# A change to a kernel

A Trainium2 kernel in raw Bass. Each change is traced through the code before it is run; then its result is given, and at the end why.

## The inputs

From the reference program:

~~~python
kernel_name = 'mk_adj_preln_d4_adj_r2_f3cd3f'
~~~

The reference program's inputs, by name, type and shape:

~~~text
x: float32 [2048, 512]
adj: float32 [2048, 2048]
L0_gnn_W_seq: float32 [512, 512]
L0_gnn_a1: float32 [32]
L0_gnn_a2: float32 [32]
L0_gnn_W_out: float32 [512, 512]
L0_gnn_b_out: float32 [512]
L1_gnn_W1: float32 [512, 64]
L1_gnn_W2: float32 [64, 64]
L1_gnn_W3: float32 [512, 64]
L1_gnn_U1_0: float32 [512, 512]
L1_gnn_U1_1: float32 [512, 512]
L1_gnn_U2_0: float32 [512, 512]
L1_gnn_U2_1: float32 [512, 512]
L1_gnn_gamma: float32 [512]
L1_gnn_beta: float32 [512]
L2_gnn_W: float32 [8, 512, 64]
L2_gnn_a1: float32 [8, 64]
L2_gnn_a2: float32 [8, 64]
L2_gnn_W1: float32 [256, 512]
L2_gnn_b1: float32 [256]
L2_gnn_W2: float32 [128, 256]
L2_gnn_b2: float32 [128]
L2_gnn_W3: float32 [256, 128]
L2_gnn_b3: float32 [256]
L2_gnn_W4: float32 [512, 256]
L2_gnn_b4: float32 [512]
L3_gnn_W_q: float32 [512, 512]
L3_gnn_b_q: float32 [512]
L3_gnn_W_k: float32 [512, 512]
L3_gnn_b_k: float32 [512]
L3_gnn_W_v: float32 [512, 512]
L3_gnn_b_v: float32 [512]
~~~

## The kernel

This version passes the check below. Parts that the changes do not touch are left out, as marked.

~~~python
from contextlib import ExitStack
import numpy as np
import concourse.bass as bass
from concourse import mybir
F32 = mybir.dt.float32
BF16 = mybir.dt.bfloat16
ALU = mybir.AluOpType
ACT = mybir.ActivationFunctionType
AX = mybir.AxisListType
N = 2048
D = 512
P = 128
NT = N // P
KC = D // P
PARTS = 3
EPS = 1e-5
class Link:
    def __init__(self, eng, sem, base=0):
        self.eng, self.sem, self.base, self.k = eng, sem, base, 0
    def __call__(self, ins):
        self.k += 1
        ins.then_inc(self.sem, 1)
        self.eng.wait_ge(self.sem, self.base + self.k)
def cols(t, width):
    return bass.ds(t * width, width)
class Program:
# ... lines 27 to 40 left out
    def sb(self, name, shape, dt=F32):
        return self.ctx.enter_context(self.nc.sbuf_tensor(f"{name}_{self.n}", shape, dt))
    def ps(self, name, shape, dt=F32):
        return self.ctx.enter_context(self.nc.psum_tensor(f"{name}_{self.n}", shape, dt))
    def sem(self, name):
        sem = self.nc.alloc_semaphore(f"{name}_{self.n}")
        if not name.rstrip("01").endswith("stored"):
            self.sems.append(sem)
        return sem
    def passed(self, eng):
        eng.sem_inc(self.ticks, 1)
# ... lines 52 to 69 left out
def transpose_adjacency(pr, c, adj, adjT_dram):
    nc = pr.nc
    adjT = c["adjT"]
    with pr.stage():
# ... lines 74 to 78 left out
        turn_done = pr.sem("turn_done")
        kept = pr.sem("kept")
# ... lines 81 to 126 left out
def norm_and_turn(pr, c, x_dram, h_dram=None):
# ... lines 128 to 137 left out
    x_loaded = [pr.sem(f"x_loaded{u}") for u in range(2)]
    mv_done, std_done, h_done = pr.sem("mv_done"), pr.sem("std_done"), pr.sem("h_done")
    turn_done, hT_done = pr.sem("turn_done"), pr.sem("hT_done")
    order = pr.sem("order")
# ... lines 142 to 149 left out
        link = Link(dve, order, (2 * i + u) * 4)
# ... lines 151 to 171 left out
            ins = nc.tensor.transpose(turned[:, k, :], h[u][:, k * P:(k + 1) * P], c["id32"][:])
# ... lines 173 to 180 left out
def heads_project(pr, c, x_dram, w, a1, a2, seq_dram, scores, H, DH):
    nc = pr.nc
    with pr.stage():
# ... lines 184 to 189 left out
        w_loaded, a_loaded = pr.sem("w_loaded"), pr.sem("a_loaded")
        proj_done, seq_done, scored = pr.sem("proj_done"), pr.sem("seq_done"), pr.sem("scored")
        stored = [pr.sem(f"stored{u}") for u in range(2)]
        order = pr.sem("order_scores")
# ... lines 194 to 232 left out
            pe.sem_inc(f["turn_done"], 2)
# ... lines 234 to 258 left out
def heads_factors(pr, c, scores, fac, arow_dram, H):
    nc = pr.nc
    with pr.stage():
# ... lines 262 to 266 left out
        order, top_done, all_done = pr.sem("order"), pr.sem("top_done"), pr.sem("all_done")
        turn_done, rows_done, stored = pr.sem("turn_done"), pr.sem("rows_done"), pr.sem("stored")
# ... lines 269 to 289 left out
                ins = nc.tensor.transpose(turned[:, t, :], scores[:, 0, t, :], c["id32"][:])
# ... lines 291 to 305 left out
def heads_attend(pr, c, fac, seq_dram, arow_dram, hid_dram, H, DH, g, HG):
    nc = pr.nc
    adjT = c["adjT"]
    W = DH + 1
# ... lines 310 to 313 left out
    with pr.stage():
# ... lines 315 to 317 left out
        with pr.nc.sbuf_tensor(f"split0_{pr.n}", [P, HG, 2, W], F32) as r0, \
# ... lines 319 to 323 left out
            order, hi_done, split_done = pr.sem("order"), pr.sem("hi_done"), pr.sem("split_done")
# ... lines 325 to 397 left out
        S = pr.sb("S", [P, NT, 2, W])
# ... lines 399 to 404 left out
        order = pr.sem("order_mix")
# ... lines 406 to 478 left out
def tile_loads(pr, sp_loads):
    def run(eng, freed):
        for u in range(2):
            for buf, src, sem in sp_loads:
                eng.dma_start(buf[u][:], src(u)).then_inc(sem[u], 16)
        with eng.Fori(1, NT // 2) as i:
            for u in range(2):
                for s in freed:
                    eng.wait_ge(s, 2 * i + u + 1)
                for buf, src, sem in sp_loads:
                    eng.dma_start(buf[u][:], src(2 * i + u)).then_inc(sem[u], 16)
    return run
def heads_out(pr, c, hid_dram, x_dram, out_dram, w, brow):
    nc = pr.nc
    with pr.stage():
# ... lines 494 to 498 left out
        w_loaded = pr.sem("w_loaded")
        hid_loaded, x_loaded, stored = ([pr.sem(f"{n}{u}") for u in range(2)] for n in ("hid_loaded", "x_loaded", "stored"))
        turn_done, hT_done, prod_done, low_done, e_done, out_done, order = (
            pr.sem(n) for n in ("turn_done", "hT_done", "prod_done", "low_done", "e_done", "out_done", "order"))
        block = pr.block()
        @block.sync
        def _(sp):
            sp.dma_start(wsb[:], w.rearrange("(k p) n -> p k n", p=P)).then_inc(w_loaded, 16)
            sp.dma_start(bsb[:], brow.broadcast_to([P, D])).then_inc(w_loaded, 16)
# ... lines 508 to 518 left out
        def _(pe):
            pe.sem_inc(turn_done, 2)
            pe.sem_inc(prod_done, 2)
            pe.wait_ge(w_loaded, 32)
# ... lines 523 to 528 left out
                        ins = nc.tensor.transpose(turned[:, k, :], hid[u][:, k * P:(k + 1) * P], c["id32"][:])
# ... lines 530 to 536 left out
        def _(act):
            act.sem_inc(hT_done, 2)
            act.sem_inc(e_done, 2)
            with act.Fori(0, NT // 2) as i:
                for u in range(2):
# ... lines 542 to 544 left out
                    nc.scalar.copy(hT[u][:], turned[:]).then_inc(hT_done, 1)
                    act.wait_ge(low_done, t + 3)
                    nc.scalar.activation(e[u][:], low[u][:], ACT.Exp).then_inc(e_done, 1)
        @block.vector
        def _(dve):
            dve.sem_inc(low_done, 2)
            dve.sem_inc(out_done, 2)
            dve.wait_ge(w_loaded, 32)
            with dve.Fori(0, NT // 2) as i:
                for u in range(2):
# ... lines 555 to 564 left out
                    dve.wait_ge(x_loaded[u], 16 * i + 16)
                    nc.vector.tensor_tensor(y[u][:], y[u][:], x[u][:], ALU.add).then_inc(out_done, 1)
def features_keys(pr, c, x_dram, h_dram, w1, w2, w3, QW, K):
    nc = pr.nc
    with pr.stage():
        f = norm_and_turn(pr, c, x_dram)
        w1s, w3s, w2s = pr.sb("w1", [P, KC, 64]), pr.sb("w3", [P, KC, 64]), pr.sb("w2", [64, 64])
# ... lines 572 to 574 left out
        w_loaded = pr.sem("w_loaded")
        stored = [pr.sem(f"stored{u}") for u in range(2)]
        kq_done, q_done, qw_done, copied = (pr.sem(n) for n in ("kq_done", "q_done", "qw_done", "copied"))
        block = pr.block()
        @block.sync
        def _(sp):
            sp.dma_start(w1s[:], w1.rearrange("(k p) n -> p k n", p=P)).then_inc(w_loaded, 16)
            sp.dma_start(w3s[:], w3.rearrange("(k p) n -> p k n", p=P)).then_inc(w_loaded, 16)
            sp.dma_start(w2s[:], w2).then_inc(w_loaded, 16)
# ... lines 584 to 599 left out
        def _(pe):
            pe.sem_inc(f["turn_done"], 2)
            pe.sem_inc(kq_done, 2)
            pe.wait_ge(w_loaded, 48)
            with pe.Fori(0, NT // 2) as i:
                for u in range(2):
# ... lines 606 to 608 left out
                    pe.wait_ge(copied, t)
# ... lines 610 to 613 left out
                    ins.then_inc(kq_done, 1)
                    pe.wait_ge(q_done, t + 1)
                    pr.passed(pe)
                    nc.tensor.matmul(qw[:], w2s[:], qT[:], start=True, stop=True).then_inc(qw_done, 1)
        @block.scalar
        def _(act):
            act.sem_inc(f["hT_done"], 2)
            with act.Fori(0, NT // 2) as i:
                for u in range(2):
                    t = 2 * i + u
                    f["act_std"](act, i, u)
                    f["act_hT"](act, i, u, kq_done)
                    act.wait_ge(kq_done, t + 3)
                    nc.scalar.copy(qT[:], kq[:, 1, :]).then_inc(q_done, 1)
                    nc.scalar.copy(K[:, cols(t, P)], kq[:, 0, :])
                    act.wait_ge(qw_done, t + 1)
                    nc.scalar.copy(QW[:, cols(t, P)], qw[:]).then_inc(copied, 1)
def walk(pr, c, s, xf_dram, xf_new, z_dram, z_new, u1):
    nc = pr.nc
    adjT = c["adjT"]
    with pr.stage():
        XP = pr.sb("XP", [P, NT, PARTS, D], BF16)
        with nc.sbuf_tensor(f"rest0_{pr.n}", [P, D], F32) as r0, nc.sbuf_tensor(f"rest1_{pr.n}", [P, D], F32) as r1:
            rest = [r0, r1]
            loaded = [pr.sem(f"loaded{u}") for u in range(2)]
            order, cast_done, split_done = pr.sem("order"), pr.sem("cast_done"), pr.sem("split_done")
            with nc.Block() as block:
# ... lines 641 to 644 left out
                def _(dve):
                    with dve.Fori(0, NT // 2) as i:
                        for u in range(2):
                            t = 2 * i + u
                            dve.wait_ge(loaded[u], 16 * i + 16)
                            for p in range(1, PARTS):
                                dve.wait_ge(cast_done, t * (PARTS - 1) + p)
                                nc.vector.tensor_tensor(rest[u][:], rest[u][:], XP[:, t, p - 1, :], ALU.subtract) \
                                    .then_inc(order, 1)
                @block.scalar
                def _(act):
                    act.sem_inc(split_done, 2)
                    with act.Fori(0, NT // 2) as i:
                        for u in range(2):
                            t = 2 * i + u
                            act.wait_ge(loaded[u], 16 * i + 16)
                            for p in range(PARTS):
                                if p:
                                    act.wait_ge(order, t * (PARTS - 1) + p)
                                nc.scalar.copy(XP[:, t, p, :], rest[u][:]) \
                                    .then_inc(cast_done if p < PARTS - 1 else split_done, 1)
        usb = pr.sb("u1", [P, KC, D])
        xf, z, new, zo = ([pr.sb(f"{n}{u}", [P, D]) for u in range(2)] for n in ("xf", "z", "new", "zo"))
        nT = [pr.sb(f"nT{u}", [P, KC, P]) for u in range(2)]
        inv = [pr.sb(f"inv{u}", [P, 1]) for u in range(2)]
# ... lines 670 to 674 left out
        xf_loaded, z_loaded, n_stored, z_stored = ([pr.sem(f"{n}{u}") for u in range(2)]
                                                   for n in ("xf_loaded", "z_loaded", "n_stored", "z_stored"))
        acc_done, new_done, turn_done, nT_done, prod_done, z_done, order = (
            pr.sem(n) for n in ("acc_done", "new_done", "turn_done", "nT_done", "prod_done", "z_done", "order_walk"))
        block = pr.block()
        @block.sync
        def _(sp):
            sp.dma_start(usb[:], u1.rearrange("(k p) n -> p k n", p=P)).then_inc(u_loaded, 16)
            tile_loads(pr, [(xf, lambda t: xf_dram[cols(t, P), :], xf_loaded),
                            (z, lambda t: z_dram[cols(t, P), :], z_loaded)])(sp, [new_done, z_done])
        @block.gpsimd
        def _(pool):
            with pool.Fori(0, NT // 2) as i:
                for u in range(2):
                    t = 2 * i + u
                    pool.wait_ge(new_done, t + 3)
                    pool.dma_start(xf_new[cols(t, P), :], new[u][:]).then_inc(n_stored[u], 16)
                    pool.wait_ge(z_done, t + 3)
                    pr.passed(pool)
                    pool.dma_start(z_new[cols(t, P), :], zo[u][:]).then_inc(z_stored[u], 16)
            for u in range(2):
                pool.wait_ge(n_stored[u], 16 * (NT // 2))
                pool.wait_ge(z_stored[u], 16 * (NT // 2))
        @block.tensor
        def _(pe):
            def product(t, u):
                pe.wait_ge(new_done, t + 1)
# ... lines 702 to 708 left out
            def project(t, u):
                pe.wait_ge(new_done, t + 3)
                pe.wait_ge(nT_done, t + 2)
                for k in range(KC):
                    ins = nc.tensor.transpose(turned[:, k, :], new[u][:, k * P:(k + 1) * P], c["id32"][:])
                ins.then_inc(turn_done, 1)
                pe.wait_ge(nT_done, t + 3)
                pe.wait_ge(z_done, t + 2)
                for k in range(KC):
                    ins = nc.tensor.matmul(prod[:], nT[u][:, k, :], usb[:, k, :], start=(k == 0), stop=(k == KC - 1))
                ins.then_inc(prod_done, 1)
            pe.sem_inc(turn_done, 2)
            pe.sem_inc(prod_done, 2)
            pe.wait_ge(u_loaded, 16)
            product(0, 0)
            with pe.Fori(0, NT // 2 - 1) as i:
                for u in range(2):
                    product(2 * i + u + 1, 1 - u)
                    project(2 * i + u, u)
            product(NT - 1, 1)
            project(NT - 2, 0)
            project(NT - 1, 1)
        @block.scalar
        def _(act):
            act.sem_inc(nT_done, 2)
            with act.Fori(0, NT // 2) as i:
                for u in range(2):
                    t = 2 * i + u
                    act.wait_ge(turn_done, t + 3)
                    act.wait_ge(prod_done, t + 1)
                    nc.scalar.copy(nT[u][:], turned[:]).then_inc(nT_done, 1)
        @block.vector
        def _(dve):
            dve.sem_inc(new_done, 2)
            dve.sem_inc(z_done, 2)
            with dve.Fori(0, NT // 2) as i:
                for u in range(2):
                    t = 2 * i + u
                    link = Link(dve, order, t * 3)
                    dve.wait_ge(acc_done, t + 1)
                    link(nc.vector.tensor_scalar(inv[u][:], deg[u][:, 0:1], 1.0, 1e-12, ALU.add, ALU.max))
                    link(nc.vector.reciprocal(inv[u][:], inv[u][:]))
                    dve.wait_ge(xf_loaded[u], 16 * i + 16)
                    dve.wait_ge(n_stored[u], 16 * i)
                    dve.wait_ge(turn_done, t + 1)
                    link(nc.vector.tensor_tensor(new[u][:], acc[u][:], xf[u][:], ALU.add))
                    nc.vector.tensor_scalar(new[u][:], new[u][:], inv[u][:, 0:1], None, ALU.mult).then_inc(new_done, 1)
                    dve.wait_ge(prod_done, t + 3)
                    dve.wait_ge(z_loaded[u], 16 * i + 16)
# ... lines 758 to 781 stand in the diff
        o = pr.ps("o", [P, D])
# ... lines 783 to 813 stand in the diff
            for u in range(2):
                pool.wait_ge(n_stored[u], 16 * (NT // 2))
# ... lines 816 to 832 stand in the diff
                    for q in range(4):
# ... lines 834 to 941 stand in the diff
        rows = pr.sb("rows", [P, 2, D])
        z, x, y = ([pr.sb(f"{n}{u}", [P, D]) for u in range(2)] for n in ("z", "x", "y"))
        stats = [pr.sb(f"stats{u}", [P, 6]) for u in range(2)]
        mv = [pr.sb(f"mv{u}", [P, 2]) for u in range(2)]
        std, rstd = ([pr.sb(f"{n}{u}", [P, 1]) for u in range(2)] for n in ("std", "rstd"))
        z_loaded, x_loaded, stored = ([pr.sem(f"{n}{u}") for u in range(2)] for n in ("z_loaded", "x_loaded", "stored"))
        r_loaded, mv_done, std_done, out_done, order = (
            pr.sem(n) for n in ("r_loaded", "mv_done", "std_done", "out_done", "order"))
        block = pr.block()
        @block.sync
        def _(sp):
            sp.dma_start(rows[:, 0, :], gamma.broadcast_to([P, D])).then_inc(r_loaded, 16)
            sp.dma_start(rows[:, 1, :], beta.broadcast_to([P, D])).then_inc(r_loaded, 16)
            tile_loads(pr, [(z, lambda t: z_dram[cols(t, P), :], z_loaded),
                            (x, lambda t: x_dram[cols(t, P), :], x_loaded)])(sp, [out_done])
        @block.gpsimd
        def _(pool):
            with pool.Fori(0, NT // 2) as i:
                for u in range(2):
                    pool.wait_ge(out_done, 2 * i + u + 3)
                    pool.dma_start(out_dram[cols(2 * i + u, P), :], y[u][:]).then_inc(stored[u], 16)
            for u in range(2):
                pool.wait_ge(stored[u], 16 * (NT // 2))
        @block.scalar
        def _(act):
            with act.Fori(0, NT // 2) as i:
                for u in range(2):
                    act.wait_ge(mv_done, 2 * i + u + 1)
                    nc.scalar.activation(std[u][:], mv[u][:, 1:2], ACT.Sqrt, bias=c["eps"][:, 0:1]).then_inc(std_done, 1)
        @block.vector
        def _(dve):
            dve.sem_inc(out_done, 2)
            dve.wait_ge(r_loaded, 32)
            with dve.Fori(0, NT // 2) as i:
                for u in range(2):
                    t = 2 * i + u
                    link = Link(dve, order, t * 5)
                    dve.wait_ge(z_loaded[u], 16 * i + 16)
                    link(nc.vector.bn_stats(stats[u][:], z[u][:]))
                    pr.passed(dve)
                    nc.vector.bn_aggr(mv[u][:], stats[u][:]).then_inc(mv_done, 1)
                    dve.wait_ge(mv_done, t + 1)
                    dve.wait_ge(std_done, t + 1)
                    link(nc.vector.reciprocal(rstd[u][:], std[u][:]))
                    dve.wait_ge(stored[u], 16 * i)
                    link(nc.vector.tensor_scalar(y[u][:], z[u][:], mv[u][:, 0:1], rstd[u][:, 0:1], ALU.subtract, ALU.mult))
                    link(nc.vector.tensor_tensor(y[u][:], y[u][:], rows[:, 0, :], ALU.mult))
                    link(nc.vector.tensor_tensor(y[u][:], y[u][:], rows[:, 1, :], ALU.add))
                    dve.wait_ge(x_loaded[u], 16 * i + 16)
                    nc.vector.tensor_tensor(y[u][:], y[u][:], x[u][:], ALU.add).then_inc(out_done, 1)
def heads_mlp(pr, c, hid_dram, x_dram, out_dram, w1, w2, w3, w4, b1, b2, b3, b4):
    nc = pr.nc
    with pr.stage():
        w1s, w2s, w3s, w4s = (pr.sb("w1", [P, KC, 256]), pr.sb("w2", [P, 2, 128]), pr.sb("w3", [P, 256]),
# ... lines 996 to 1002 left out
        w_loaded = pr.sem("w_loaded")
        hid_loaded, x_loaded, stored = ([pr.sem(f"{n}{u}") for u in range(2)] for n in ("hid_loaded", "x_loaded", "stored"))
        low_done, e_done, elu_done, turn_done, hT_done, out_done, order = (
            pr.sem(n) for n in ("low_done", "e_done", "elu_done", "turn_done", "hT_done", "out_done", "order"))
# ... lines 1007 to 1010 left out
        def _(sp):
            for dst, src in ((w1s, w1.rearrange("(k p) n -> p k n", p=P)), (w2s, w2.rearrange("(k p) n -> p k n", p=P)),
                             (w3s, w3), (w4s, w4.rearrange("(k p) n -> p k n", p=P)), (b1s, b1), (b2s, b2), (b3s, b3),
                             (b4s, b4.broadcast_to([P, D]))):
                sp.dma_start(dst[:], src).then_inc(w_loaded, 16)
            tile_loads(pr, [(hid, lambda t: hid_dram[cols(t, P), :], hid_loaded),
                            (x, lambda t: x_dram[cols(t, P), :], x_loaded)])(sp, [out_done])
# ... lines 1018 to 1026 left out
        def _(pe):
            pe.wait_ge(w_loaded, 128)
            with pe.Fori(0, NT // 2) as i:
                for u in range(2):
# ... lines 1031 to 1033 left out
                    for k in range(KC):
                        ins = nc.tensor.transpose(turned[:, k, :], hid[u][:, k * P:(k + 1) * P], c["id32"][:])
                    ins.then_inc(turn_done, 1)
                    pe.wait_ge(hT_done, t + 1)
                    for m in range(2):
                        for k in range(KC):
                            ins = nc.tensor.matmul(o1[:, m, :], w1s[:, k, m * P:(m + 1) * P], hT[:, k, :],
# ... lines 1041 to 1047 left out
                    for m in range(2):
                        ins = nc.tensor.matmul(o3[:, m, :], w3s[:, m * P:(m + 1) * P], o2s[:], start=True, stop=True)
# ... lines 1050 to 1056 left out
        def _(act):
            act.wait_ge(w_loaded, 128)
            with act.Fori(0, NT // 2) as i:
                for u in range(2):
                    t = 2 * i + u
                    act.wait_ge(low_done, t + 1)
                    nc.scalar.activation(e[u][:], low[u][:], ACT.Exp).then_inc(e_done, 1)
                    act.wait_ge(turn_done, t + 1)
                    nc.scalar.copy(hT[:], turned[:]).then_inc(hT_done, 1)
                    act.wait_ge(l_done[0], t + 1)
                    for m in range(2):
                        ins = nc.scalar.activation(o1s[:, m, :], o1[:, m, :], ACT.Relu, bias=b1s[:, m:m + 1])
                    ins.then_inc(r_done[0], 1)
                    act.wait_ge(l_done[1], t + 1)
                    nc.scalar.activation(o2s[:], o2[:], ACT.Relu, bias=b2s[:, 0:1]).then_inc(r_done[1], 1)
                    act.wait_ge(l_done[2], t + 1)
                    for m in range(2):
                        ins = nc.scalar.activation(o3s[:, m, :], o3[:, m, :], ACT.Relu, bias=b3s[:, m:m + 1])
                    ins.then_inc(r_done[2], 1)
        @block.vector
        def _(dve):
            dve.sem_inc(out_done, 2)
            dve.wait_ge(w_loaded, 128)
            with dve.Fori(0, NT // 2) as i:
                for u in range(2):
# ... lines 1082 to 1087 left out
                    nc.vector.scalar_tensor_tensor(out=hid[u][:], in0=e[u][:], scalar=-1.0, in1=hid[u][:],
                                                   op0=ALU.add, op1=ALU.add).then_inc(elu_done, 1)
# ... lines 1090 to 1092 left out
                    dve.wait_ge(x_loaded[u], 16 * i + 16)
                    nc.vector.tensor_tensor(y[u][:], y[u][:], x[u][:], ALU.add).then_inc(out_done, 1)
def project_qkv(pr, c, x_dram, wq, wk, wv, bq, bk, bv, q_dram, kT, V):
    nc = pr.nc
    with pr.stage():
# ... lines 1098 to 1102 left out
        w_loaded = pr.sem("w_loaded")
        stored = [pr.sem(f"stored{u}") for u in range(2)]
        q_done, k_done, v_done, q_out, k_out, v_out = (pr.sem(n) for n in ("q_done", "k_done", "v_done", "q_out", "k_out", "v_out"))
        block = pr.block()
        @block.sync
        def _(sp):
            for dst, src in zip(w, (wq, wk, wv)):
                sp.dma_start(dst[:], src.rearrange("(k p) n -> p k n", p=P)).then_inc(w_loaded, 16)
            sp.dma_start(bqs[:], bq).then_inc(w_loaded, 16)
            sp.dma_start(bks[:], bk).then_inc(w_loaded, 16)
            sp.dma_start(bvs[:], bv.broadcast_to([P, D])).then_inc(w_loaded, 16)
# ... lines 1114 to 1124 left out
        def _(dve):
            dve.sem_inc(f["h_done"], 2)
            dve.wait_ge(w_loaded, 96)
            with dve.Fori(0, NT // 2) as i:
                for u in range(2):
# ... lines 1130 to 1132 left out
                    nc.vector.tensor_tensor(V[:, t, :], vp[:], bvs[:], ALU.add).then_inc(v_out, 1)
        @block.tensor
        def _(pe):
            pe.sem_inc(f["turn_done"], 2)
            pe.sem_inc(v_done, 2)
            pe.wait_ge(w_loaded, 96)
# ... lines 1139 to 1155 left out
        def _(act):
            act.sem_inc(f["hT_done"], 2)
            act.wait_ge(w_loaded, 96)
            with act.Fori(0, NT // 2) as i:
                for u in range(2):
# ... lines 1161 to 1163 left out
                    act.wait_ge(q_done, t + 1)
# ... lines 1165 to 1172 left out
def masked_attention(pr, c, q_dram, kT, V, adj, x_dram, out_dram):
    nc = pr.nc
    SCALE = float(D) ** -0.5
    with pr.stage():
# ... lines 1177 to 1181 left out
        mx, nmx, S, inv = ([pr.sb(f"{n}{u}", [P, 1]) for u in range(2)] for n in ("mx", "nmx", "S", "inv"))
        zps = pr.ps("zps", [P, N])
        tw = [pr.ps(f"tw{u}", [P, 4, P]) for u in range(2)]
        o = pr.ps("o", [P, D])
        q_loaded, a_loaded, x_loaded, stored = ([pr.sem(f"{n}{u}") for u in range(2)]
                                                for n in ("q_loaded", "a_loaded", "x_loaded", "stored"))
        z_done, z_read, max_done, exp_done, turn_done, quad_done, pv_done, out_done, order = (
            pr.sem(n) for n in ("z_done", "z_read", "max_done", "exp_done", "turn_done", "quad_done", "pv_done",
# ... lines 1190 to 1205 left out
        def _(pe):
            def logits(i, u):
                t = 2 * i + u
                pe.wait_ge(q_loaded[u], 16 * i + 16)
                pe.wait_ge(z_read, t)
                for n in range(4):
                    for k in range(KC):
                        ins = nc.tensor.matmul(zps[:, n * 512:(n + 1) * 512], qT[u][:, k, :], kT[:, k, n * 512:(n + 1) * 512],
                                               start=(k == 0), stop=(k == KC - 1))
                ins.then_inc(z_done, 1)
            def values(i, u):
                t = 2 * i + u
                pe.wait_ge(exp_done, t + 3)
                for q in range(4):
                    pe.wait_ge(quad_done, 4 * t + q + 1)
                    for k in range(4):
                        b = 4 * q + k
                        ins = nc.tensor.transpose(tw[q % 2][:, k, :], e[u][:, b * P:(b + 1) * P], c["id32"][:])
                    ins.then_inc(turn_done, 1)
                pe.wait_ge(out_done, t + 2)
                for q in range(4):
                    pe.wait_ge(quad_done, 4 * t + q + 3)
                    for j in range(4 * q, 4 * q + 4):
                        ins = nc.tensor.matmul(o[:], eT[:, j, :], V[:, j, :], start=(j == 0), stop=(j == NT - 1))
                ins.then_inc(pv_done, 1)
# ... lines 1231 to 1242 left out
        def _(act):
            def exps(i, u):
                t = 2 * i + u
                act.wait_ge(max_done, t + 1)
                act.wait_ge(pv_done, t + 1)
                act.wait_ge(out_done, t + 1)
                nc.scalar.activation(e[u][:], z[:], ACT.Exp, bias=nmx[u][:, 0:1], accum_out=S[u][:, 0:1]).then_inc(exp_done, 1)
# ... lines 1250 to 1297 left out
    ins = {"x": a["x"], "adj": a["adj"]}
# ... lines 1299 to 1321 left out
def build(nc, ins, out, stop=99):
    pr = Program(nc)
    root = ExitStack()
    with root:
        def sb(name, shape, dt=F32):
            return root.enter_context(nc.sbuf_tensor(name, shape, dt))
        def dram(name, shape=(N, D), dt=F32):
            return nc.dram_tensor(name, list(shape), dt, kind="Internal").ap()
        c = dict(id32=sb("id32", [P, P]), id16=sb("id16", [P, P], BF16), ones16=sb("ones16", [P, 2], BF16),
                 zero16=sb("zero16", [P, 512], BF16), eps=sb("eps", [P, 1]))
# ... lines 1332 to 1382 left out
    ins = {k[3:]: nc.dram_tensor(k, v.shape, mybir.dt.from_np(v.dtype), kind="ExternalInput").ap()
           for k, v in arrays.items()}
# ... lines 1385 to 1388 left out
~~~

## The check

Each version is built for the chip and then run in the instruction-level simulator with its race detector on. The run must end, and the outputs must be finite and agree with the reference within bounds. A version can fail by a data race, a semaphore race, a deadlock, NaN or inf, wrong values, a read of memory that it has not written, or a refusal by the build. The simulator fills memory that was never written with NaN and refuses most reads of bytes that still belong to an earlier tile. The race detector takes semaphore waits and drains, with what follows from them, as order. Queue order serves between TensorE's matmuls and transposes, except in the row-tile case below; on another engine it does not order a compute instruction's write after an earlier compute instruction's read, whatever the distance. It also counts as data races, when nothing orders them, two engines on one PSUM bank and 32-partition quadrant, reads included; two matmuls from different row tiles of one tiling mode into one bank and quadrant; and two Pool instructions in which different Q7 cores both read or both write the same 16 partitions, the cores being counted from each operand's start partition. A wait on an engine's compute instruction covers its earlier compute instructions. Most reads of SBUF or PSUM bytes last written under another tensor's name are refused, padding included.

## Change 1, to the kernel above

~~~diff
--- before.py
+++ after.py
@@ -758,24 +758,32 @@
                     dve.wait_ge(z_stored[u], 16 * i)
                     nc.vector.tensor_tensor(zo[u][:], prod[:], z[u][:], ALU.add).then_inc(z_done, 1)
 P_TOP = 0.9
-ROUNDS = 24
+FIRST = 13
+ALL = 24
 WIDTH = 9.94
 def top_attention(pr, c, last, xa_dram, xa_new, z_dram, z_new, u2, QW, K, w1, w2, w3, QWn, Kn):
     nc = pr.nc
     G = 4
+    NG = NT // G
     with pr.stage():
         Xa = pr.sb("Xa", [P, NT, D])
-        E = pr.sb("E", [P, G, N])
-        junk = pr.sb("junk", [P, G, N], BF16)
+        E = [pr.sb(f"E{u}", [P, G, N]) for u in range(2)]
+        below = [pr.sb(f"below{u}", [P, N]) for u in range(2)]
+        junk = [below[k // 2][:].bitcast(BF16)[:, (k % 2) * N:(k % 2 + 1) * N] for k in range(4)]
         WT = [pr.sb(f"WT{u}", [P, NT, P]) for u in range(2)]
         usb = pr.sb("u2", [P, KC, D])
         w1s, w3s, w2s = pr.sb("w1", [P, KC, 64]), pr.sb("w3", [P, KC, 64]), pr.sb("w2", [64, 64])
         qs = [pr.sb(f"qs{u}", [64, P]) for u in range(G)]
         qT = pr.sb("qT", [64, P])
-        steps = pr.sb("steps", [P, ROUNDS])
-        mx, nmx, S, goal, lo, mid, th, F, hit, kept, inv = (
-            pr.sb(n, [P, G]) for n in ("mx", "nmx", "S", "goal", "lo", "mid", "th", "F", "hit", "kept", "inv"))
-        z, zo, new = ([pr.sb(f"{n}{u}", [P, D]) for u in range(2)] for n in ("z", "zo", "new"))
+        ratio = pr.sb("ratio", [P, ALL])
+        mx, nmx, S, goal, lo, th, F, hit, kept, low_sum, unres, thr = (
+            pr.sb(n, [P, G]) for n in ("mx", "nmx", "S", "goal", "lo", "th", "F", "hit", "kept", "low_sum", "unres", "thr"))
+        inv = [pr.sb(f"inv{u}", [P, G]) for u in range(2)]
+        top8, sum8a, sum8b, in8 = (pr.sb(n, [P, G, 8]) for n in ("top8", "sum8a", "sum8b", "in8"))
+        flag, flagT = pr.sb("flag", [P, 32]), pr.sb("flagT", [P, 32])
+        flag1, flag4 = pr.sb("flag1", [P, 1]), pr.sb("flag4", [1, 4])
+        flagi = pr.sb("flagi", [1, 1], mybir.dt.int32)
+        z, zo, new, ys = ([pr.sb(f"{n}{u}", [P, D]) for u in range(2)] for n in ("z", "zo", "new", "ys"))
         nT = pr.sb("nT", [P, KC, P])
         zps = pr.ps("zps", [P, N])
         tw = [pr.ps(f"tw{u}", [P, 4, P]) for u in range(2)]
@@ -783,31 +791,46 @@
         y = pr.ps("y", [P, D])
         w_loaded, x_loaded, steps_set = pr.sem("w_loaded"), pr.sem("x_loaded"), pr.sem("steps_set")
         z_loaded, n_stored, z_stored = ([pr.sem(f"{n}{u}") for u in range(2)] for n in ("z_loaded", "n_stored", "z_stored"))
-        (qs_done, logits_done, max_done, exp_done, mid_done, th_done, masked, order, order2, turn_done, quad_done,
-         pv_done, new_done, y_done, z_done, kq_done, q_done, qw_done, copied) = (pr.sem(n) for n in (
-             "qs_done", "logits_done", "max_done", "exp_done", "mid_done", "th_done", "masked", "order_s", "order_e",
-             "turn_done", "quad_done", "pv_done", "new_done", "y_done", "z_done", "kq_done", "q_done", "qw_done",
-             "copied"))
+        (qs_done, logits_done, logits_kept, max_done, exp_done, masked, inv_done, order, order2, order3, turn_done, quad_done,
+         pv_done, new_done, y_done, ys_done, z_done, kq_done, q_done, qw_done, copied) = (pr.sem(n) for n in (
+             "qs_done", "logits_done", "logits_kept", "max_done", "exp_done", "masked", "inv_done", "order_group",
+             "order_rounds", "order_rest", "turn_done", "quad_done", "pv_done", "new_done", "y_done", "ys_done", "z_done",
+             "kq_done", "q_done", "qw_done", "copied"))
         QUADS = NT // 4 + 1
         block = pr.block()
+        def in_groups(eng, ahead, behind):
+            ahead(0, 0)
+            with eng.Fori(0, NG // 2 - 1) as i:
+                ahead(2 * i + 1, 1)
+                behind(2 * i, 0)
+                ahead(2 * i + 2, 0)
+                behind(2 * i + 1, 1)
+            ahead(NG - 1, 1)
+            behind(NG - 2, 0)
+            behind(NG - 1, 1)
         @block.sync
         def _(sp):
-            sp.dma_start(usb[:], u2.rearrange("(k p) n -> p k n", p=P)).then_inc(w_loaded, 16)
             sp.dma_start(w1s[:], w1.rearrange("(k p) n -> p k n", p=P)).then_inc(w_loaded, 16)
             sp.dma_start(w3s[:], w3.rearrange("(k p) n -> p k n", p=P)).then_inc(w_loaded, 16)
             sp.dma_start(w2s[:], w2).then_inc(w_loaded, 16)
+            sp.dma_start(usb[:], u2.rearrange("(k p) n -> p k n", p=P)).then_inc(w_loaded, 16)
             sp.dma_start(Xa[:], xa_dram.rearrange("(t p) n -> p t n", p=P)).then_inc(x_loaded, 16)
             tile_loads(pr, [(z, lambda t: z_dram[cols(t, P), :], z_loaded)])(sp, [z_done])
         @block.gpsimd
         def _(pool):
-            for k in range(ROUNDS):
-                ins = nc.gpsimd.memset(steps[:, k:k + 1], WIDTH / 2 ** (k + 1))
-            ins.then_inc(steps_set, 1)
+            for k in range(ALL):
+                ins = nc.gpsimd.memset(ratio[:, k:k + 1], float(np.exp(WIDTH / 2 ** (k + 1))))
+            nc.gpsimd.memset(flag[:], 0.0).then_inc(steps_set, 1)
+            pool.sem_inc(z_done, 2)
             with pool.Fori(0, NT // 2) as i:
                 for u in range(2):
                     t = 2 * i + u
                     pool.wait_ge(new_done, t + 3)
                     pool.dma_start(xa_new[cols(t, P), :], new[u][:]).then_inc(n_stored[u], 16)
+                    pool.wait_ge(ys_done, t + 3)
+                    pool.wait_ge(z_loaded[u], 16 * i + 16)
+                    pool.wait_ge(z_stored[u], 16 * i)
+                    nc.gpsimd.tensor_tensor(zo[u][:], ys[u][:], z[u][:], ALU.add).then_inc(z_done, 1)
                     pool.wait_ge(z_done, t + 3)
                     pr.passed(pool)
                     pool.dma_start(z_new[cols(t, P), :], zo[u][:]).then_inc(z_stored[u], 16)
@@ -816,17 +839,16 @@
                 pool.wait_ge(z_stored[u], 16 * (NT // 2))
         @block.tensor
         def _(pe):
-            pe.wait_ge(w_loaded, 64)
-            pe.wait_ge(x_loaded, 16)
-            with pe.Fori(0, NT // G) as g:
+            def logits(g, v):
                 for u in range(G):
                     t = G * g + u
                     pe.wait_ge(qs_done, t + 1)
-                    pe.wait_ge(exp_done, t)
+                    pe.wait_ge(logits_kept, t)
                     for n in range(4):
                         ins = nc.tensor.matmul(zps[:, n * 512:(n + 1) * 512], qs[u][:], K[:, n * 512:(n + 1) * 512],
                                                start=True, stop=True)
                     ins.then_inc(logits_done, 1)
+            def values(g, v):
                 for u in range(G):
                     t = G * g + u
                     pe.wait_ge(masked, t + 1)
@@ -834,108 +856,175 @@
                         pe.wait_ge(quad_done, t * QUADS + q + 1)
                         for k in range(4):
                             b = 4 * q + k
-                            ins = nc.tensor.transpose(tw[(u * QUADS + q) % 2][:, k, :], E[:, u, b * P:(b + 1) * P], c["id32"][:])
+                            ins = nc.tensor.transpose(tw[(u * QUADS + q) % 2][:, k, :], E[v][:, u, b * P:(b + 1) * P], c["id32"][:])
                         ins.then_inc(turn_done, 1)
-                    pe.wait_ge(quad_done, t * QUADS + 4 + 2)
                     pe.wait_ge(copied, t)
-                    for j in range(NT):
-                        ins = nc.tensor.matmul(o[:], WT[u % 2][:, j, :], Xa[:, j, :], start=(j == 0), stop=(j == NT - 1))
+                    for q in range(4):
+                        pe.wait_ge(quad_done, t * QUADS + q + 3)
+                        for j in range(4 * q, 4 * q + 4):
+                            ins = nc.tensor.matmul(o[:], WT[u % 2][:, j, :], Xa[:, j, :], start=(j == 0), stop=(j == NT - 1))
                     ins.then_inc(pv_done, 1)
                     pe.wait_ge(new_done, t + 3)
                     for k in range(KC):
                         ins = nc.tensor.transpose(tw[(u * QUADS + 4) % 2][:, k, :], new[u % 2][:, k * P:(k + 1) * P], c["id32"][:])
                     ins.then_inc(turn_done, 1)
                     pe.wait_ge(quad_done, (t + 1) * QUADS + 2)
-                    pe.wait_ge(z_done, t + 2)
+                    pe.wait_ge(ys_done, t + 2)
                     for k in range(KC):
                         ins = nc.tensor.matmul(y[:], nT[:, k, :], usb[:, k, :], start=(k == 0), stop=(k == KC - 1))
                     ins.then_inc(y_done, 1)
                     if not last:
-                        for v, ws in enumerate((w3s, w1s)):
+                        for w, ws in enumerate((w3s, w1s)):
                             for k in range(KC):
-                                ins = nc.tensor.matmul(o[0:64, v * P:(v + 1) * P], ws[:, k, :], nT[:, k, :],
+                                ins = nc.tensor.matmul(o[0:64, w * P:(w + 1) * P], ws[:, k, :], nT[:, k, :],
                                                        start=(k == 0), stop=(k == KC - 1))
                         ins.then_inc(kq_done, 1)
                         pe.wait_ge(q_done, t + 1)
                         pr.passed(pe)
                         nc.tensor.matmul(o[0:64, 2 * P:3 * P], w2s[:], qT[:], start=True, stop=True).then_inc(qw_done, 1)
+            pe.wait_ge(w_loaded, 64)
+            pe.wait_ge(x_loaded, 16)
+            in_groups(pe, logits, values)
         @block.scalar
         def _(act):
-            act.sem_inc(quad_done, 2)
-            with act.Fori(0, NT // G) as g:
+            def keep_logits(g, v):
                 for u in range(G):
+                    act.wait_ge(logits_done, G * g + u)
                     nc.scalar.copy(qs[u][:], QW[:, cols(G * g + u, P)]).then_inc(qs_done, 1)
                 for u in range(G):
                     t = G * g + u
+                    act.wait_ge(logits_done, t + 1)
+                    nc.scalar.copy(E[v][:, u, :], zps[:]).then_inc(logits_kept, 1)
+            def exps(g, v):
+                for u in range(G):
+                    t = G * g + u
                     act.wait_ge(max_done, t + 1)
-                    nc.scalar.activation(E[:, u, :], zps[:], ACT.Exp, bias=nmx[:, u:u + 1],
+                    nc.scalar.activation(E[v][:, u, :], E[v][:, u, :], ACT.Exp, bias=nmx[:, u:u + 1],
                                          accum_out=S[:, u:u + 1]).then_inc(exp_done, 1)
-                with act.Fori(0, ROUNDS + 1) as k:
-                    act.wait_ge(mid_done, g * (ROUNDS + 1) + k + 1)
-                    nc.scalar.activation(th[:], mid[:], ACT.Exp).then_inc(th_done, 1)
+            def serve(g, v):
+                act.wait_ge(inv_done, g + 1)
                 for u in range(G):
                     t = G * g + u
                     for q in range(4):
                         act.wait_ge(turn_done, t * QUADS + q + 1)
                         nc.scalar.copy(WT[u % 2][:, 4 * q:4 * q + 4, :], tw[(u * QUADS + q) % 2][:]).then_inc(quad_done, 1)
+                    act.wait_ge(pv_done, t + 1)
+                    act.wait_ge(n_stored[u % 2], (2 * g + u // 2) * 16)
+                    ins = nc.scalar.activation(new[u % 2][:], o[:], ACT.Copy, scale=inv[v][:, u:u + 1]).then_inc(new_done, 1)
                     act.wait_ge(turn_done, (t + 1) * QUADS)
                     nc.scalar.copy(nT[:], tw[(u * QUADS + 4) % 2][:]).then_inc(quad_done, 1)
-                    if not last:
+                    act.wait_ge(y_done, t + 1)
+                    act.wait_ge(z_done, t + 1)
+                    nc.scalar.copy(ys[u % 2][:], y[:]).then_inc(ys_done, 1)
+                    if last:
+                        act.wait_ge(new_done, t + 3)
+                        act.sem_inc(copied, 1)
+                    else:
                         act.wait_ge(kq_done, t + 1)
                         nc.scalar.copy(Kn[:, cols(t, P)], o[0:64, 0:P])
                         nc.scalar.copy(qT[:], o[0:64, P:2 * P]).then_inc(q_done, 1)
                         act.wait_ge(qw_done, t + 1)
                         nc.scalar.copy(QWn[:, cols(t, P)], o[0:64, 2 * P:3 * P]).then_inc(copied, 1)
+            act.sem_inc(quad_done, 2)
+            act.sem_inc(new_done, 2)
+            act.sem_inc(ys_done, 2)
+            keep_logits(0, 0)
+            exps(0, 0)
+            with act.Fori(0, NG // 2 - 1) as i:
+                keep_logits(2 * i + 1, 1)
+                serve(2 * i, 0)
+                exps(2 * i + 1, 1)
+                keep_logits(2 * i + 2, 0)
+                serve(2 * i + 1, 1)
+                exps(2 * i + 2, 0)
+            keep_logits(NG - 1, 1)
+            serve(NG - 2, 0)
+            exps(NG - 1, 1)
+            serve(NG - 1, 1)
         @block.vector
         def _(dve):
-            dve.sem_inc(new_done, 2)
-            dve.sem_inc(z_done, 2)
-            dve.wait_ge(steps_set, 1)
-            with dve.Fori(0, NT // G) as g:
-                link = Link(dve, order, g * (G + 3))
+            def halve(Ev, k, link):
+                link(nc.vector.tensor_scalar(th[:], lo[:], ratio[:, bass.ds(k, 1)], None, ALU.mult))
+                for u in range(G):
+                    ins = nc.vector.scalar_tensor_tensor(out=junk[u], in0=Ev[:, u, :], scalar=th[:, u:u + 1],
+                                                         in1=Ev[:, u, :], op0=ALU.is_ge, op1=ALU.mult,
+                                                         accum_out=F[:, u:u + 1])
+                link(ins)
+                link(nc.vector.tensor_tensor(hit[:], F[:], goal[:], ALU.is_ge))
+                link(nc.vector.tensor_tensor(hit[:], hit[:], th[:], ALU.mult))
+                link(nc.vector.tensor_tensor(lo[:], lo[:], hit[:], ALU.max))
+            def single_out(Ev, halvings, link):
+                link(nc.vector.tensor_scalar(th[:], lo[:], float(np.exp(WIDTH / 2 ** halvings)) * (1 + 1e-6), None, ALU.mult))
+                for u in range(G):
+                    link(nc.vector.scalar_tensor_tensor(out=below[u % 2][:], in0=Ev[:, u, :], scalar=th[:, u:u + 1],
+                                                        in1=Ev[:, u, :], op0=ALU.is_lt, op1=ALU.mult,
+                                                        accum_out=low_sum[:, u:u + 1]))
+                    link(nc.vector.max(top8[:, u, :], below[u % 2][:]))
+                link(nc.vector.tensor_copy(sum8a[:, :, 0:1], top8[:, :, 0:1]))
+                link(nc.vector.tensor_tensor(sum8a[:, :, 1:8], top8[:, :, 1:8], top8[:, :, 0:7], ALU.add))
+                link(nc.vector.tensor_copy(sum8b[:, :, 0:2], sum8a[:, :, 0:2]))
+                link(nc.vector.tensor_tensor(sum8b[:, :, 2:8], sum8a[:, :, 2:8], sum8a[:, :, 0:6], ALU.add))
+                link(nc.vector.tensor_copy(sum8a[:, :, 0:4], sum8b[:, :, 0:4]))
+                link(nc.vector.tensor_tensor(sum8a[:, :, 4:8], sum8b[:, :, 4:8], sum8b[:, :, 0:4], ALU.add))
+                link(nc.vector.tensor_tensor(F[:], goal[:], S[:], ALU.subtract))
+                link(nc.vector.tensor_tensor(F[:], F[:], low_sum[:], ALU.add))
+                link(nc.vector.tensor_tensor(in8[:], sum8a[:], F[:].unsqueeze(2).broadcast_to([P, G, 8]), ALU.is_lt))
+                link(nc.vector.tensor_copy(unres[:].unsqueeze(2), in8[:, :, 7:8]))
+                link(nc.vector.tensor_scalar(in8[:, :, 0:7], in8[:, :, 0:7], -4.0, 4.0, ALU.mult, ALU.add))
+                link(nc.vector.tensor_tensor(sum8b[:, :, 1:8], in8[:, :, 0:7], top8[:, :, 1:8], ALU.max))
+                link(nc.vector.tensor_copy(sum8b[:, :, 0:1], top8[:, :, 0:1]))
+                link(nc.vector.tensor_reduce(thr[:], sum8b[:], AX.X, ALU.min))
+            HALVE, SINGLE = 5, 23
+            BODY = G + 2 + SINGLE + 8 + 1
+            def search(g, v):
+                Ev = E[v]
+                link = Link(dve, order, g * BODY)
                 for u in range(G):
                     t = G * g + u
-                    dve.wait_ge(logits_done, t + 1)
-                    link(nc.vector.tensor_reduce(mx[:, u:u + 1], zps[:], AX.X, ALU.max))
+                    dve.wait_ge(logits_kept, t + 1)
+                    link(nc.vector.tensor_reduce(mx[:, u:u + 1], Ev[:, u, :], AX.X, ALU.max))
                     nc.vector.tensor_scalar(nmx[:, u:u + 1], mx[:, u:u + 1], -1.0, None, ALU.mult).then_inc(max_done, 1)
                 dve.wait_ge(exp_done, G * (g + 1))
-                link(nc.vector.memset(lo[:], -WIDTH))
+                link(nc.vector.memset(lo[:], float(np.exp(-WIDTH))))
                 link(nc.vector.tensor_scalar(goal[:], S[:], P_TOP, None, ALU.mult))
                 pr.passed(dve)
-                with dve.Fori(0, ROUNDS) as k:
-                    r = g * ROUNDS + k
-                    nc.vector.tensor_scalar(mid[:], lo[:], steps[:, bass.ds(k, 1)], None, ALU.add).then_inc(mid_done, 1)
-                    dve.wait_ge(th_done, g * (ROUNDS + 1) + k + 1)
-                    for u in range(G):
-                        ins = nc.vector.scalar_tensor_tensor(out=junk[:, u, :], in0=E[:, u, :], scalar=th[:, u:u + 1],
-                                                             in1=E[:, u, :], op0=ALU.is_ge, op1=ALU.mult,
-                                                             accum_out=F[:, u:u + 1])
-                    inner = Link(dve, order2, r * 3)
-                    inner(ins)
-                    inner(nc.vector.tensor_tensor(hit[:], F[:], goal[:], ALU.is_ge))
-                    inner(nc.vector.scalar_tensor_tensor(out=lo[:], in0=hit[:], scalar=steps[:, bass.ds(k, 1)], in1=lo[:],
-                                                         op0=ALU.mult, op1=ALU.add))
-                nc.vector.tensor_copy(mid[:], lo[:]).then_inc(mid_done, 1)
-                dve.wait_ge(th_done, (g + 1) * (ROUNDS + 1))
+                with dve.Fori(0, FIRST) as k:
+                    inner = Link(dve, order2, (g * FIRST + k) * HALVE)
+                    halve(Ev, k, inner)
+                    assert inner.k == HALVE
+                n = link.k
+                single_out(Ev, FIRST, link)
+                assert link.k - n == SINGLE, link.k - n
+                link(nc.vector.tensor_reduce(flag[:, 0:1], unres[:], AX.X, ALU.max))
+                link(nc.vector.transpose(flagT[:], flag[:]))
+                link(nc.vector.tensor_reduce(flag1[:], flagT[:], AX.X, ALU.max))
+                for q in range(4):
+                    link(nc.vector.tensor_copy(flag4[0:1, q:q + 1], flag1[32 * q:32 * q + 1, :]))
+                link(nc.vector.tensor_reduce(flagi[:], flag4[:], AX.X, ALU.max))
+                with dve.If(dve.value_load(flagi[0:1, 0:1], min_val=0, max_val=1) > 0):
+                    with dve.Fori(FIRST, ALL) as k:
+                        inner = Link(dve, order3, (k - FIRST) * HALVE)
+                        halve(Ev, k, inner)
+                    inner = Link(dve, order3, (ALL - FIRST) * HALVE)
+                    single_out(Ev, ALL, inner)
+                    inner(nc.vector.tensor_tensor(hit[:], lo[:], thr[:], ALU.subtract))
+                    inner(nc.vector.tensor_tensor(hit[:], hit[:], unres[:], ALU.mult))
+                    inner(nc.vector.tensor_tensor(thr[:], thr[:], hit[:], ALU.add))
+                    dve.sem_clear(order3)
                 for u in range(G):
-                    ins = nc.vector.scalar_tensor_tensor(out=E[:, u, :], in0=E[:, u, :], scalar=th[:, u:u + 1],
-                                                         in1=E[:, u, :], op0=ALU.is_ge, op1=ALU.mult,
+                    ins = nc.vector.scalar_tensor_tensor(out=Ev[:, u, :], in0=Ev[:, u, :], scalar=thr[:, u:u + 1],
+                                                         in1=Ev[:, u, :], op0=ALU.is_ge, op1=ALU.mult,
                                                          accum_out=kept[:, u:u + 1]).then_inc(masked, 1)
                 dve.wait_ge(masked, G * (g + 1))
-                link(nc.vector.reciprocal(inv[:], kept[:]))
-                for u in range(G):
-                    t = G * g + u
-                    dve.wait_ge(pv_done, t + 1)
-                    dve.wait_ge(n_stored[u % 2], (2 * g + u // 2) * 16)
-                    ins = nc.vector.tensor_scalar(new[u % 2][:], o[:], inv[:, u:u + 1], None, ALU.mult)
-                    ins.then_inc(new_done, 1)
-                    if last:
-                        dve.wait_ge(new_done, t + 3)
-                        dve.sem_inc(copied, 1)
-                    dve.wait_ge(y_done, t + 1)
-                    dve.wait_ge(z_loaded[u % 2], (2 * g + u // 2) * 16 + 16)
-                    dve.wait_ge(z_stored[u % 2], (2 * g + u // 2) * 16)
-                    nc.vector.tensor_tensor(zo[u % 2][:], y[:], z[u % 2][:], ALU.add).then_inc(z_done, 1)
+                nc.vector.reciprocal(inv[v][:], kept[:]).then_inc(inv_done, 1)
+                dve.wait_ge(inv_done, g + 1)
+                link.k += 1
+                dve.sem_inc(order, 1)
+                assert link.k == BODY, (link.k, BODY)
+            dve.wait_ge(steps_set, 1)
+            with dve.Fori(0, NG // 2) as i:
+                search(2 * i, 0)
+                search(2 * i + 1, 1)
 def norm_add(pr, c, z_dram, x_dram, out_dram, gamma, beta):
     nc = pr.nc
     with pr.stage():
~~~

### Trace

1. The hunks in order, without judgement.
   - Constants: `ROUNDS` becomes `FIRST = 13` and `ALL = 24`, and `NG = NT // G` = 4.
   - SBUF: `E` becomes two buffers, and `below` and `ys` are new pairs. `junk` is four bf16 views of `below`. `ratio`, `thr`, `unres`, `top8`, `sum8a/b`, `in8`, `flag*` are added, and `inv` becomes a pair.
   - Semaphores: `logits_kept`, `inv_done`, `order3`, `ys_done` are new; `mid_done` and `th_done` go.
   - `in_groups` staggers the groups. The sync queue moves the `usb` load.
   - Pool: fills `ratio` and `flag`, and now computes `zo`.
   - PE: `logits` waits on `logits_kept`; `values` reads `E[v]`, waits `quad_done` per quad, and waits `ys_done`.
   - ACT: `keep_logits`, `exps`, `serve`. ACT now writes `new` and `ys`.
   - DVE: `halve`, `single_out`, `search`, with an `If` on a loaded flag and a clear of `order3`.

2. Space, from the printed shapes. `Xa` 32 KiB, `E` 64, `below` 16, `WT` 16, `usb` 8, `w1s`+`w3s` 2, `w2s` 0.25, `qs` 2, `qT` 0.5, the four `[P, D]` pairs 16, and `nT` 2. That is 158.75 KiB, plus under 1 KiB of small tiles. `QW`, `K`, `QWn`, `Kn` are allocated in left-out lines; at N fp32 each they add 32 KiB, giving about 192 KiB. The Trainium skill gives about 208 KiB usable. Whether anything else is resident stands in left-out lines, so no refusal follows.

3. Do the views in `junk` collide? `junk[0]` and `junk[1]` are elements 0..2047 and 2048..4095 of `below[0]` seen as bf16, and `junk[2]`, `junk[3]` lie likewise in `below[1]`. They are disjoint within a halving. `link(ins)` waits on the last of the four, which covers the earlier three, before the next halving rewrites them.

4. Does the count of `order` agree? `single_out` links 1 + 8 + 6 + 2 + 1 + 1 + 1 + 1 + 1 + 1 = 23 = `SINGLE`. The flag part links reduce, transpose, reduce, four copies, reduce = 8. `BODY` = 4 + 2 + 23 + 8 + 1 = 38, with the last one from `dve.sem_inc(order, 1)`. `halve` links 5 = `HALVE`. The asserts hold.

5. Who writes the flag bytes first? Pool does `nc.gpsimd.memset(flag[:], 0.0).then_inc(steps_set, 1)` and DVE waits for it. Columns 1..31 are therefore zero before the 32x32 block transpose. After the transpose, `flag1` at partitions 0, 32, 64, 96 holds the maxima that `flag4` gathers.

6. Can clearing `order3` race? Every increment comes from a DVE instruction that DVE itself waits for, and the clear follows the last wait on that same engine. Each taken branch starts from 0. Inside the block no other engine touches it.

7. ACT and PE at the first group: does every wait have a producer that can run? ACT starts with `keep_logits(0, 0)`, whose first loop is
   `act.wait_ge(logits_done, G * g + u)` then `nc.scalar.copy(qs[u][:], ...).then_inc(qs_done, 1)`.
   Only when all four trips are over does the second loop run
   `nc.scalar.copy(E[v][:, u, :], zps[:]).then_inc(logits_kept, 1)`.
   PE starts with `logits(0, 0)`, with
   `pe.wait_ge(qs_done, t + 1)`, `pe.wait_ge(logits_kept, t)` and then `ins.then_inc(logits_done, 1)`.

8. By hand, g = 0, all three semaphores at 0.
   - ACT u=0: needs `logits_done` ≥ 0, passes; `qs_done` = 1.
   - PE t=0: `qs_done` ≥ 1 and `logits_kept` ≥ 0 hold; `logits_done` = 1.
   - ACT u=1: needs `logits_done` ≥ 1, passes; `qs_done` = 2.
   - PE t=1: `qs_done` ≥ 2 holds, and `logits_kept` ≥ 1 is needed while it is 0. PE stops.
   - ACT u=2: needs `logits_done` ≥ 2 while it is 1. ACT stops.

   ACT would raise `logits_kept` to 1 only in its second loop, past the u=2 wait. PE would raise `logits_done` to 2 only past the `logits_kept` wait. That is a cycle of two.

9. Could another increment break the cycle? `logits_kept` is raised only by the ACT copy into `E`, and `logits_done` only by PE in `logits`. The preloads in the printed blocks are `quad_done`, `new_done`, `ys_done` on ACT and `z_done` on Pool; neither of these two gets one. The whole `top_attention` is printed across the diff except for context lines of declarations and Pool's closing waits, so there is no hidden preload inside its engine programs. A middle group behaves alike: for g = 1, u=2 asks for 6 while PE at t=5 asks `logits_kept` ≥ 5 with only 4 done. A single `zps` of four banks forces the alternation that the first ACT loop forbids.

10. Does PE reach `logits` at all? `pe.wait_ge(w_loaded, 64)` meets four loads of 16, and `x_loaded` gets 16. Both are satisfied, so the stop is at t=1.

11. Other places, briefly.
    - `inv[0]` rewritten at g=2: DVE has waited for `logits_kept` of group 2, which ACT gives after `serve(0)`. That is ordered.
    - `E[0]` overwritten by `keep_logits(2)`: ACT has passed every `turn_done` of group 0.
    - `S` rewritten by `exps(g+1)`: `max_done` comes after search g. It closes.
    - `zo` is added on Pool from SBUF `ys` and `z`, not from PSUM, so it is legal for the engine.

12. Weighing. No race or unwritten read was found ahead of the first group. The wait cycle between ACT at u=2 and PE at t=1 depends on no timing, and it is met in the first group of this stage. DVE and Pool then wait behind it for `logits_kept` and `new_done`. The forecast is that the run never ends. A refusal by the build over the integer flag or the space is only a remote alternative.

Verdict before the run: it deadlocks (chance of passing: 2 in 100).

### Result

The version deadlocked.

~~~text
DeadlockException: Deadlock detected!
simulate(): machine quiescent with 34 timeline(s) still parked — deadlock:
  core 0 I-16101: parked on SemWait { wait: SyncWait { sync_type: semaphore, id: 119, ant_name: Some("z_done_12"), wait_mode: sem_ge_reg, wait_value: None, wait_reg: Some("SP_tmp_6274") }, receive_overhead_ns: 0 }
  core 0 I-16104: parked on SemWait { wait: SyncWait { sync_type: semaphore, id: 116, ant_name: Some("new_done_12"), wait_mode: sem_ge_reg, wait_value: None, wait_reg: Some("Pool_tmp_6331") }, receive_overhead_ns: 8 }
  core 0 I-6389: parked on SemWait { wait: SyncWait { sync_type: semaphore, id: 104, ant_name: Some("logits_kept_12"), wait_mode: sem_ge_imm, wait_value: Some(1), wait_reg: None }, receive_overhead_ns: 29 }
  core 0 I-7518: parked on SemWait { wait: SyncWait { sync_type: semaphore, id: 103, ant_name: Some("logits_done_12"), wait_mode: sem_ge_imm, wait_value: Some(2), wait_reg: None }, receive_overhead_ns: 8 }
[cut]
~~~

## Trying a fix

Step 8 found this: `logits_kept_12` awaiting 1 is PE at t=1, `logits_done_12` awaiting 2 is ACT at u=2. The `qs` refill needs only the previous group's reads finished, a count of `G * g`; the added `u` asks for its own group's matmuls.

~~~diff
--- before.py
+++ after.py
@@ -890,5 +890,5 @@
             def keep_logits(g, v):
                 for u in range(G):
-                    act.wait_ge(logits_done, G * g + u)
+                    act.wait_ge(logits_done, G * g)
                     nc.scalar.copy(qs[u][:], QW[:, cols(G * g + u, P)]).then_inc(qs_done, 1)
                 for u in range(G):
~~~

With `G * g`, ACT fills all four `qs` tiles and then alternates with PE over `zps`. The count still covers every earlier read of `qs`, so no write races a matmul. No space or increment count changes. The remaining risk is a fault hidden behind group 0: the integer flag and its branch, the clear of `order3`, or the new handshakes over `ys_done` and `z_done`. Recounting the latter found them closed, so a pass is likely. Chance of passing: 84 in 100.

The patched version passed the check.

The run confirms that the cycle is gone and that the later groups end within bounds; it was not run on a chip. The patch cures the fault. The wait it keeps adds no order: the preceding group's second loop already waited for `logits_done` up to `G * g`, and for group 0 the count is 0. Nothing of the change is given up, and the code shows no other place to mend.

## Why change 1 failed

The rule comes from the code: each of the two waits stands ahead of the only increment that could satisfy the other. Before the change the `qs` copies had no wait; ACT's `turn_done` waits of the previous group, which follow PE's logits there, protected their reuse. A chip would hang too (not run); the Trainium skill's page on debugging hangs names unsatisfiable semaphore waits as a cause.

The trace in hindsight. The forecast was right. Steps 8 and 9 decided it, and their account of the two waits holds. One number in step 2 is false: "under 1 KiB of small tiles". The printed shapes give 96 + 192 + 32 + 512 + 256 + 24 = 1112 bytes, which changes nothing in the verdict. Step 2 leans on unprinted lines for what else is resident in SBUF, beyond the constants that `build` prints. Step 9's list of lines outside the diff is one short: `for q in range(4):` in PE's `values` stands outside it too. All of these lines are printed in the kernel above, and none of them is a preload. The result settles the doubt about the build in step 12, since the simulation started. The failing run never reached the later groups of steps 9 and 11; the patched version ran through them and passed.

To carry over. When a change adds a per-item wait inside a loop that must finish before a second loop on the same engine signals, run the first group by hand and check that the other engine can give each awaited count without a signal from that second loop.
